# A change to a kernel

A Trainium2 kernel in raw Bass. Each change is traced through the code before it is run; then its result is given, and at the end why.

## The inputs

From the reference program:

~~~python
kernel_name = 'mk_gnn_preln_d1_gnn_r8_da53ee'
_drawn_inputs = setup_inputs
def setup_inputs(seed: int=0):
    np.random.seed(seed)
    _w = jnp.asarray
    def _rec_inputs():
        import jax
        import jax.numpy as jnp
        _gk = jax.random.key(seed)
        x = -0.000202 + 1 * jax.random.normal(jax.random.fold_in(_gk, 1), (6250, 128), jnp.float32)
        src = jax.random.randint(jax.random.fold_in(_gk, 2), (200000,), 0, 6250, jnp.int32)
        dst = jnp.minimum((6250 * jax.random.uniform(jax.random.fold_in(_gk, 3), (200000,)) ** 2.0).astype(jnp.int32), 49999)
        _o = jnp.argsort(dst, stable=True)
        src = src[_o]
        dst = dst[_o]
        return (x, src, dst)
    x, src, dst = _rec_inputs()
    def _L0_gnn_setup():
        import jax, jax.numpy as jnp
        import numpy as np
        N_NODES = 6250
        N_EDGES = 50000
        IN_DIM = 128
        HIDDEN = 128
        OUT_DIM = 128
        MIX = 4
        def _gelu(x):
            return jax.nn.gelu(x, approximate=False)
        key = jax.random.key(seed)
        ks = jax.random.split(key, 8)
        X = jax.random.normal(ks[0], (N_NODES, IN_DIM), dtype=jnp.float32)
        edge_index = jax.random.randint(ks[1], (2, N_EDGES), 0, N_NODES, dtype=jnp.int64)
        s = lambda fan_in: 1.0 / np.sqrt(fan_in)
        W1 = jax.random.uniform(ks[2], (HIDDEN, IN_DIM), jnp.float32, -s(IN_DIM), s(IN_DIM))
        b1 = jax.random.uniform(ks[3], (HIDDEN,), jnp.float32, -s(IN_DIM), s(IN_DIM))
        WA = jax.random.uniform(ks[4], (HIDDEN, HIDDEN), jnp.float32, -s(HIDDEN), s(HIDDEN))
        WB = jax.random.uniform(ks[5], (MIX, HIDDEN), jnp.float32, -s(HIDDEN), s(HIDDEN))
        W2 = jax.random.uniform(ks[6], (OUT_DIM, 2 * HIDDEN), jnp.float32, -s(2 * HIDDEN), s(2 * HIDDEN))
        b2 = jax.random.uniform(ks[7], (OUT_DIM,), jnp.float32, -s(2 * HIDDEN), s(2 * HIDDEN))
        return {'X': X, 'edge_index': edge_index, 'W1': W1, 'b1': b1, 'WA': WA, 'WB': WB, 'W2': W2, 'b2': b2}
    _L0_gnn_all = _L0_gnn_setup()
    _L0_gnn_in = {k: v for k, v in _L0_gnn_all.items() if k in ('W1', 'b1', 'WA', 'WB', 'W2', 'b2')}
    del _L0_gnn_all
    return {'x': x, 'src': src, 'dst': dst, 'L0_gnn_W1': _L0_gnn_in['W1'], 'L0_gnn_b1': _L0_gnn_in['b1'], 'L0_gnn_WA': _L0_gnn_in['WA'], 'L0_gnn_WB': _L0_gnn_in['WB'], 'L0_gnn_W2': _L0_gnn_in['W2'], 'L0_gnn_b2': _L0_gnn_in['b2']}
def setup_inputs(seed=0):
    import zlib
    import numpy as np
    out = dict(_drawn_inputs(seed))
    spreads = {}
    factors = {'L0_gnn_b1': 6.811, 'L0_gnn_WA': 8.0, 'L0_gnn_WB': 8.0}
    for name, (base, spread) in spreads.items():
        noise = np.random.default_rng([zlib.crc32(name.encode()), seed]).standard_normal(out[name].shape)
        drawn = base * np.exp(spread * noise) if base else spread * noise
        out[name] = jnp.asarray(drawn.astype(out[name].dtype))
    for name, factor in factors.items():
        out[name] = (out[name] * factor).astype(out[name].dtype)
    return out
~~~

## The kernel

This version passes the check below. Parts that the changes do not touch are left out, as marked.

~~~python
import concourse.bass as bass
from concourse import mybir
from contextlib import ExitStack
P = 128
N = 6250
E = 200000
D = 128
MIX = 4
PL = MIX + 1
SPL = 3
NT = -(-N // P)
NCH = -(-NT // 4)
# ... lines 13 to 16 left out
ET = 1568
GP = 112
GC = ET // GP
# ... lines 20 to 36 stand in the diff
TILE0 = {k: sum(TO[j] - FROM[j] for j in ORDER[:ORDER.index(k)]) for k in ORDER}
GROUP0 = {k: sum(GROUPS[j] for j in ORDER[:ORDER.index(k)]) for k in ORDER}
CTT = sum(TO[k] - FROM[k] for k in range(K))
CGG = sum(GROUPS)
EXACT = 256
# ... lines 42 to 48 stand in the diff
TG = G1 - G0
NG = TG // G
NA = N - D0 + W
R = 12
ROW = 140
# ... lines 54 to 61 stand in the diff
EV_LAST = 2 * MIX
EV_BANK = [2, 4, 5, 6]
MB = 4
EB = 6
HA = 8
HB = 4
LEAD = 16
CROW = LEAD + SPL * MIX * D
CB = 3
AB = 7
# ... lines 72 to 79 stand in the diff
CUT = 5120
CUT_TILE = 1420
CUT_GROUP = (CUT_TILE - G0) // G
# ... lines 83 to 86 left out
STEPS = ET // U
NGG = ET // G
# ... lines 89 to 91 left out
class Count:
    def __init__(self, chunk, index, number, first):
# ... lines 94 to 97 left out
        self.size = GSZ[chunk]
# ... lines 99 to 102 left out
        self.at = at
        self.unit = unit
        self.gathers = gathers
        self.counts = counts
# ... lines 107 to 109 left out
    at = [((i + 0.5) / len(part), n, x) for n, part in enumerate((a, b)) for i, x in enumerate(part)]
    return [x for _, _, x in sorted(at)]
def schedule():
    out, g0, low, tile, number = [], 0, 0, 0, 0
    for stage in range(S + 1):
# ... lines 115 to 117 left out
        mine = weave(mine, [(0, j) for j in range(low, low + LOW_GROUPS[stage])])
        low += LOW_GROUPS[stage]
        counts = []
        for c, j in mine:
            counts.append(Count(c, j, number, tile))
            number += 1
            tile += GSZ[c]
        first, last = (6 if stage == 1 else 2, NT - 3) if stage else (0, PRE)
        late, until = (0 if stage else 2), (NT - 6 if stage == S else slots)
        for q in range(slots):
            out.append(Slot(stage, q, q if stage else None,
                            [g0 + g for g in share(GATHERS[stage], q - late, until - late)],
                            [counts[i] for i in share(len(counts), q - first, last - first)]))
        g0 += GATHERS[stage]
    return out
SLOTS = schedule()
KEYS = [c.key + t for slot in SLOTS for c in slot.counts for t in range(c.size)]
CHUNK_OF = [c.chunk for slot in SLOTS for c in slot.counts for t in range(c.size)]
# ... lines 136 to 142 stand in the diff
    return (0, LOWEST) if k == 1 else (first_column(k), first_column(k) + WIDE[k])
def sum_columns(k):
    n = moving(k)[1] - moving(k)[0]
    banks = MIX if k == 1 else 2
    return [(m, n // banks * m, n // banks * (m + 1)) for m in range(banks)]
def gnn_kernel(nc, x, src_e, dst_e, dst_g, w1t, b1, wat, wbt, w2t, b2, out):
# ... lines 149 to 155 left out
    AX = mybir.AxisListType
    ctx = ExitStack()
    with ctx:
# ... lines 159 to 164 left out
        table = dram("node_table", [NN, ROW])
        parts = dram("product_parts", [P, NT, CROW], bf16)
        own = dram("own_part", [P, NT, D])
        dense_d = dram("dense_columns", [P, MIX, D0])
        rest_d = dram("gathered_columns", [P, PL, NA])
        sums_d = dram("mix_sums", [NP, NN])
        weights_d = dram("mix_weights", [WROWS, NN], bf16)
        bounds = dram("tile_bounds", [2, ET], i32)
        most_d = dram("largest_counts", [P])
        HALF = NT * PITCH[0] // 2
        ACC0 = HALF + NT * PITCH[1] // 2
        big = sb("big", [P, ACC0 + PL * NA])
        def at(first, size):
# ... lines 178 to 186 stand in the diff
        ring = q[:, RING0:RING0 + R * ROW].rearrange("p (s d) -> p s d", d=ROW)
        ring_b = q[:, RING0:RING0 + R * ROW].bitcast(bf16).rearrange("p (s d) -> p s d", d=2 * ROW)
        KEY0 = RING0 + R * ROW
        nkey_b = q[:, KEY0:KEY0 + CTT]
        KA_WORDS = -(-CTT // 2)
        key_a = q[:, KEY0 + CTT:KEY0 + CTT + KA_WORDS].bitcast(f16)
        HOT0 = KEY0 + CTT + KA_WORDS
        hot_a = q[:, HOT0:HOT0 + HA * NT * CW // 2].bitcast(bf16).rearrange("p (s n) -> p s n", s=HA)
        STAGE0 = HOT0 + HA * NT * CW // 2
        stage = q[:, STAGE0:STAGE0 + MIX * SW].rearrange("p (m n) -> p m n", m=MIX)
        sstage = sb("sstage", [NP, LOWEST])
        src_g = sb("src_g", [P, TG], i32)
        dloc_g = sb("dloc_g", [P, TG], bf16)
        base_g = sb("base_g", [1, NG], i16)
# ... lines 201 to 210 left out
        edge_t = sb("edge_t", [P, 2 * K + 2])
# ... lines 212 to 214 left out
        most_p = sb("most_p", [P, 1 + NAB])
        smax = sb("smax", [1, K])
# ... lines 217 to 222 left out
        work = pro(HALF, 12 * 512).rearrange("p (k n) -> p k n", k=12)
        z = [work[:, i, :].rearrange("p (a d) -> p a d", d=D) for i in (0, 1)]
        hn = [work[:, i, :] for i in (2, 3)]
        ht = [work[:, i, :] for i in (4, 5, 6)]
        gu = [work[:, i, :] for i in (7, 8)]
# ... lines 228 to 234 stand in the diff
        w2b_sb = pro(WORK1 + 3 * P, D)
# ... lines 236 to 245 stand in the diff
        left = pro(t0[1], TAIL[1]).rearrange("p (b x) -> p b x", b=2)
        dstg = big[0:GP, t0[2]:t0[2] + TAIL[2]].bitcast(i32).rearrange("p (c e) -> p c e", c=GC)
        gmin = big[0:GP, TAIL0 - 2 * GC:TAIL0 - GC].bitcast(i32)
# ... lines 249 to 257 stand in the diff
        row2 = pro(p0[0], PP[0]).rearrange("p (b a d) -> p b a d", b=2, a=2)
        row2_b = pro(p0[0], PP[0]).bitcast(bf16).rearrange("p (b a d) -> p b a d", b=2, a=2)
        cf = pro(p0[1], PP[1]).rearrange("p (b a m d) -> p b a m d", b=FBUFS, a=2, m=MIX)
# ... lines 261 to 263 left out
        dst_r = q[:, 0:ET].bitcast(i32)
        tmin_b = q[:, ET:2 * ET].bitcast(i32)
        src_r = q[:, 2 * ET:2 * ET + TO[K - 1]].bitcast(i32)
        assert 2 * ET + TO[K - 1] <= KEY0
# ... lines 268 to 288 stand in the diff
        dloc_a = at(GEN0 + ET, ET)
        tmin_a = at(GEN0 + 2 * ET, ET).bitcast(i32)
        low_a = at(GEN0 + 3 * ET, NGG)
        base_a = big[0:1, GEN0 + 3 * ET + NGG:GEN0 + 3 * ET + NGG + NGG // 2].bitcast(i16)
        tmax_a = q[0:1, KEY0:KEY0 + ET].bitcast(i32)
# ... lines 294 to 300 stand in the diff
        assert sum(EARLY) <= CUT - D0
        weights_e = big[0:WROWS, EARLY0:EARLY0 + EARLY[0]].bitcast(bf16)
        sums_e = at(EARLY0 + EARLY[0], EARLY[1]).rearrange("p (m a) -> p m a", m=NP)
# ... lines 304 to 309 left out
        assert L2 + WROWS * NL // 2 <= KEY0
        LATE = [(slice(0, LATE_COLS[0]), slice(0, SPLIT), slice(0, SPLIT)),
# ... lines 312 to 318 stand in the diff
        assert KEY0 + 16 * D <= E1 and KEY0 + 2 * ET + P <= E1
        ps = ctx.enter_context(nc.psum_tensor("ps", [P, 8, 512], f32))
# ... lines 321 to 340 left out
        keys_ready = sem("keys_ready")
# ... lines 342 to 367 left out
        row_stored = [sem(f"row_stored{i}") for i in range(2)]
        own_ready = sem("own_ready")
# ... lines 370 to 376 stand in the diff
        masks_ready = sem("masks_ready")
        group_summed = sem("group_summed")
# ... lines 379 to 384 left out
        cbuf_loaded = [sem(f"cbuf_loaded{i}") for i in range(CB)]
# ... lines 386 to 427 left out
        def group_psum(g, c0, c1):
            first = SLOT * (g % 2)
            return ps[:, GBANKS[g // 2 % 2], first + c0:first + c1]
        block = ctx.enter_context(nc.Block())
        def tiles(c):
            return range(4 * c, min(4 * c + 4, NT))
        def cols(c):
# ... lines 435 to 443 stand in the diff
        assert sorted(a for e in ETILES for a in range(*e)) == list(range(NT))
        def agg(c, m0, m1):
            a0, a1 = ETILES[c]
            if a0 < DT:
                return dn[:, m0:m1, P * a0:P * a1]
            return acc[:, m0:m1, P * a0 - D0:P * a1 - D0]
        def weights_of(c):
            a0, a1 = ETILES[c]
            if c < FIRST_LATE:
                return weights_e[:, P * a0 - SPLIT:P * a1 - SPLIT]
            first = P * a0 if P * a0 < SPLIT else SPLIT + P * a0 - CUT
            return weights_l[:, first:first + P * (a1 - a0)]
# ... lines 456 to 462 left out
        def flagged(eng):
            eng.wait_ge(flag_ready, 1)
# ... lines 465 to 471 stand in the diff
        def _(sp):
            sp.dma_start(x_sb[:, XQ[0]:XQ[1], :], x[:, XQ[0]:XQ[1], :]).then_inc(ld_x[0], 16)
# ... lines 474 to 483 left out
            sp.dma_start(src_r, src_e[:, 0:TO[K - 1]]).then_inc(ld_edges, 16)
            sp.dma_start(src_g[:, :], src_e[:, G0:G1]).then_inc(ld_src_g, 16)
            sp.wait_ge(bounds_ready, 2)
            sp.dma_start(bounds[0, :].rearrange("(p c) -> p c", c=GC), gmin).then_inc(st_bounds, 16)
            sp.dma_start(bounds[1, :].rearrange("(p c) -> p c", c=GC), gmax).then_inc(st_bounds, 16)
            sp.wait_ge(st_bounds, 32)
            sp.dma_start(tmin_b, bounds[0:1, :].to_broadcast([P, ET])).then_inc(ld_base, 16)
# ... lines 491 to 517 left out
            sp.wait_ge(keys_ready, 1)
            for u in range(S * NT):
# ... lines 520 to 523 left out
                if u >= CB:
                    sp.wait_ge(unit_done, u - CB + 1)
                sp.dma_start(cbuf[:, u % CB, :], parts[:, a, :]).then_inc(cbuf_loaded[u % CB], 16)
                if (s, a) in KEY_AT:
                    k = KEY_AT[s, a]
                    dst_k, src_k, tmin_k = raw(k)[0:3]
                    sp.wait_ge(keys_ready, KEYED[k] - 1)
                    if s >= 2:
                        sp.wait_ge(dense_stored, 32 * (s - 1))
                    sp.dma_start(dst_k, dst_e[:, FROM[k]:TO[k]]).then_inc(ld_raw, 16)
                    sp.dma_start(src_k, src_e[:, FROM[k]:TO[k]]).then_inc(ld_raw, 16)
                    sp.dma_start(tmin_k, bounds[0:1, FROM[k]:TO[k]].to_broadcast([P, TO[k] - FROM[k]])).then_inc(ld_raw, 16)
                if s >= 2 and a == 4:
                    k = K + 1 - s
                    sp.wait_ge(evacuated, EV * (s - 1))
                    sp.dma_start(dense_d[:, :, EDGE[k]:EDGE[k + 1]], stage[:, :, 0:WIDE[k]]).then_inc(dense_stored, 16)
                    sp.dma_start(sums_d[:, EDGE[k]:EDGE[k + 1]], sstage[:, 0:WIDE[k]]).then_inc(dense_stored, 16)
# ... lines 541 to 547 stand in the diff
                    sp.wait_ge(unit_done, NT * (S - 1) + freed)
                    sp.dma_start(x_own[:, o0:o1, :], own[:, o0:o1, :]).then_inc(own_loaded[i], 16)
                if s == S and a == 9:
                    sp.wait_ge(dense_stored, 32 * (S - 1))
                    sp.dma_start(w2a_sb, w2t[:, 0, :]).then_inc(ld_w2a, 16)
                    sp.wait_ge(added, CUT_GROUP)
                    sp.dma_start(sums_d[:, D0:CUT], acc[0:NP, MIX, 0:CUT - D0]).then_inc(early_sums_stored, 16)
                if s == S and a == 13:
                    sp.wait_ge(early_sums_stored, 16)
                    sp.dma_start(sums_e, sums_d[:, SPLIT:CUT].rearrange("r (p a) -> p r a", a=NE_))\
                        .then_inc(early_sums_loaded, 16)
                if s == S and a == 23:
                    sp.wait_ge(early_weights_ready, 1)
                    sp.dma_start(weights_d[:, SPLIT:CUT].rearrange("r (p a) -> p r a", a=NE_),
                                 parts_e.rearrange("p m s a -> p (m s) a")).then_inc(early_weights_stored, 16)
                if s == S and a == 28:
                    sp.wait_ge(early_weights_stored, 16)
                    sp.dma_start(weights_e, weights_d[:, SPLIT:CUT]).then_inc(early_weights_loaded, 16)
                if s == S and a == 18:
                    sp.wait_ge(counted, CTT)
                    sp.wait_ge(hot_b_ready, -(-CTT // HB))
                    sp.dma_start(tmin_r, bounds[0:1, :]).then_inc(rows_loaded, 16)
                    sp.dma_start(tmax_r, bounds[1:2, :]).then_inc(rows_loaded, 16)
                    sp.wait_ge(most_ready, NAB + 1)
                    sp.dma_start(most_d.rearrange("(p a) -> p a", a=1), most_p[:, NAB:NAB + 1]).then_inc(most_stored, 16)
# ... lines 573 to 575 left out
                if s == S and a >= 8 and (a - 8) % 6 == 0 and (a - 8) // 6 < S - 1:
                    k = K - 1 - (a - 8) // 6
                    if a == 8:
                        sp.wait_ge(dense_stored, 32 * (S - 1))
                    sp.dma_start(dn[:, :, EDGE[k]:EDGE[k + 1]], dense_d[:, :, EDGE[k]:EDGE[k + 1]]).then_inc(dn_loaded, 16)
            with sp.If(flagged(sp) >= 1):
                sp.wait_ge(unit_done, S * NT)
                sp.wait_ge(evacuated, EV * (S - 1) + EV_LAST)
                sp.wait_ge(added, NG)
                sp.wait_ge(dn_loaded, 16 * (S - 1))
                sp.wait_ge(early_weights_loaded, 16)
                sp.wait_ge(ga_ready, NGELU)
# ... lines 588 to 591 left out
                sp.dma_start(tmin_a, bounds[0:1, :].to_broadcast([P, ET])).then_inc(ld_general, 16)
                sp.dma_start(tmax_a, bounds[1:2, :]).then_inc(ld_general, 16)
                sp.wait_ge(general_gelu, MIX)
                sp.dma_start(dense_d, acc_g[:, 0:MIX, 0:D0]).then_inc(general_stored, 16)
                sp.dma_start(rest_d, acc_g[:, :, D0:NACC]).then_inc(general_stored, 16)
                sp.dma_start(sums_d[:, 0:CUT], acc_g[0:NP, MIX, 0:CUT]).then_inc(general_stored, 16)
                sp.wait_ge(general_stored, 48)
                sp.dma_start(dn, dense_d).then_inc(general_loaded, 16)
                sp.dma_start(acc, rest_d).then_inc(general_loaded, 16)
                sp.dma_start(sstage[:, 0:LOWEST], sums_d[:, 0:LOWEST]).then_inc(general_loaded, 16)
# ... lines 602 to 608 left out
                sp.dma_start(x_own, own).then_inc(general_loaded, 16)
                sp.wait_ge(general_loaded, 96)
            sp.wait_ge(unit_done, S * NT)
            def store_out(c):
                a0, a1 = ETILES[c]
                sp.wait_ge(res_ready, c + 1)
                sp.dma_start(out[:, a0:a1, :], res[:, c % 2, 0:a1 - a0, :]).then_inc(res_stored[c % 2], 16)
            sp.wait_ge(added, NG)
            sp.dma_start(sums_d[:, CUT:NN], acc[0:NP, MIX, CUT - D0:NN - D0]).then_inc(late_sums_stored, 16)
            sp.wait_ge(evacuated, EV * (S - 1) + EV_LAST)
            sp.dma_start(sums_d[:, 0:LOWEST], sstage[:, 0:LOWEST]).then_inc(late_sums_stored, 16)
# ... lines 620 to 639 left out
        def _(pool):
# ... lines 641 to 652 left out
            for k in range(K + 1):
                pool.memset(edge_t[:, k:k + 1], float(EDGE[k])).then_inc(smalls, 1)
            for k in range(K):
                pool.memset(edge_t[:, K + 2 + k:K + 3 + k], float(EDGE[k + 1] - CWS[k])).then_inc(smalls, 1)
            pool.memset(edge_t[:, K + 1:K + 2], float(RSQRT_BITS)).then_inc(smalls, 1)
            pool.memset(shifts[:, 0:1], 1).then_inc(smalls, 1)
            pool.memset(shifts[:, 1:2], P.bit_length() - 1).then_inc(smalls, 1)
            pool.memset(row_b[:, :, :, TP:2 * ROW], 0.0).then_inc(row_set, 1)
            pool.wait_ge(row_set, 1)
            pool.memset(row_b[:, :, :, TP:TP + 1], 1.0).then_inc(row_set, 1)
            pool.memset(big[:, ACC0:ACC0 + POOL_ZEROS], 0.0).then_inc(early_zeroed, 1)
            pool.wait_ge(ld_b2, 16)
            pool.wait_ge(row_set, 2)
            for c in range(NCH + 4):
# ... lines 667 to 671 left out
                if c >= 4:
# ... lines 673 to 676 left out
                    def part(s):
                        return row_b[:, b % 2, 0:k, TP + 1 + MIX * s:TP + 1 + MIX * (s + 1)]
                    pool.wait_ge(t_copied, b + 1)
                    pool.tensor_copy(part(0), t).then_inc(t_high, 1)
                    pool.wait_ge(t_high, b + 1)
                    pool.wait_ge(t_split, b)
                    pool.tensor_tensor(rest, t, part(0), ALU.subtract).then_inc(t_left, 1)
                    pool.wait_ge(t_left, b + 1)
                    pool.tensor_copy(part(1), rest).then_inc(t_mid, 1)
                    pool.wait_ge(t_mid, b + 1)
                    pool.tensor_tensor(part(2), rest, part(1), ALU.subtract).then_inc(t_split, 1)
            pool.wait_ge(row_stored[0], 16 * ((NCH + 1) // 2))
            pool.wait_ge(row_stored[1], 16 * (NCH // 2))
            pool.wait_ge(ld_src_g, 16)
            pool.wait_ge(keys_ready, 1)
            pool.wait_ge(own_stored, 16 * NCH)
# ... lines 693 to 700 stand in the diff
                ).then_inc(gathered[t % R], 16)
            pool.wait_ge(dense_stored, 32 * (S - 1))
            pool.memset(unit, 0.0).then_inc(chosen, 1)
# ... lines 704 to 728 left out
        def _(act):
# ... lines 730 to 737 left out
            def clear(b, a0, a1, c0=0):
                rows = at(b * HALF + a0 * PITCH[b] // 2, (a1 - a0) * PITCH[b] // 2)
                rows = rows.rearrange("p (a n) -> p a n", n=PITCH[b] // 2)[:, :, c0 // 2:]
                nc.scalar.activation(rows, zero_w[:, 0:1, None].to_broadcast([P, a1 - a0, (PITCH[b] - c0) // 2]),
                                     ACT.Copy).then_inc(counts_clear[b], 1)
            def wipe(first, size):
                nc.scalar.activation(at(first, size), zero_w[:, 0:1].to_broadcast([P, size]),
                                     ACT.Copy).then_inc(late_zeroed, 1)
# ... lines 746 to 793 left out
            act.wait_ge(keys_ready, 1)
            batches = -(-CTT // HB)
            def hot_batch(b):
# ... lines 797 to 799 left out
                act.wait_ge(keys_ready, max(KEYED[CHUNK_OF[HB * b + i]] for i in range(n)))
# ... lines 801 to 825 left out
            for i, slot in enumerate(SLOTS):
                for c in slot.counts:
# ... lines 828 to 830 left out
            for i, slot in enumerate(SLOTS):
                s = slot.stage
                k = K - s
                if s >= 2 and slot.at == 0:
                    b = k + 1
                    act.wait_ge(unit_done, NT * (s - 1))
# ... lines 837 to 846 stand in the diff
                if i == 0:
                    act.wait_ge(row_stored[0], 16 * ((NCH + 1) // 2))
# ... lines 849 to 854 stand in the diff
                    high_parts(slot.at // 2 + 1)
                if s == 0 and slot.at % 2 == 1:
                    h = slot.at // 2
                    act.wait_ge(rest_made, h + 1)
                    nc.scalar.activation(c3[:, h % PBUFS, 0:pair_size(h), LEAD + MIX * D:LEAD + 2 * MIX * D],
                                         cf[:, h % FBUFS, 0:pair_size(h), :, :].rearrange("p a m d -> p a (m d)"),
                                         ACT.Copy).then_inc(part_mid, 1)
                if s == S and slot.at >= 12 and slot.at % 3 == 0 and (slot.at - 12) // 3 < NGELU:
                    c = GELU[(slot.at - 12) // 3]
                    act.wait_ge(added, CUT_GROUP)
                    nc.scalar.activation(agg(c, 0, MIX), agg(c, 0, MIX), ACT.Gelu).then_inc(ga_ready, 1)
                if s == 1 and slot.at == 0:
                    act.wait_ge(part_lo, HALVES)
                    for i in range(PBUFS):
                        act.wait_ge(parts_stored[i], 16 * len(range(i, HALVES, PBUFS)))
                    for a0 in range(0, NT, AB):
                        clear(0, a0, a0 + AB)
# ... lines 872 to 878 stand in the diff
            evacuate(1, dn)
            with act.If(flagged(act) >= 1):
                def step(i, n):
                    for j in range(GPS):
                        act.wait_ge(group_summed, GPS * n + (NG - GPS) + j + 1)
# ... lines 884 to 891 left out
            act.wait_ge(added, NG)
            for c in range(NE + 1):
                if 1 <= c <= len(GELU) - NGELU:
                    b = GELU[NGELU + c - 1]
                    nc.scalar.activation(agg(b, 0, MIX), agg(b, 0, MIX), ACT.Gelu).then_inc(ga_ready, 1)
                if c < NE:
                    b = c
                    a0, a1 = ETILES[b]
# ... lines 900 to 904 left out
                if c >= 1:
                    b = c - 1
                    a0, a1 = ETILES[b]
# ... lines 908 to 914 left out
        def _(v):
# ... lines 916 to 921 left out
            def moments(a0, a1):
                part = x_part(a0 // 4)
                v.wait_ge(ld_x[part], 16)
# ... lines 925 to 951 left out
            def chunk_keys(k, dst, src, first, low, out_of, s7, done_sem):
                g, ng, n = GSZ[k], GROUPS[k], TO[k] - FROM[k]
# ... lines 954 to 977 left out
            def gather_keys():
                link(nc.vector.tensor_reduce(low_g, tmin_b[:, G0:G1].rearrange("p (j t) -> p j t", t=G),
                                             axis=AX.X, op=ALU.min))
# ... lines 981 to 988 left out
            v.wait_ge(smalls, 2 * K + 4)
# ... lines 990 to 993 left out
            for c in range(NCH + 3):
# ... lines 995 to 1002 left out
                if c == 1:
                    v.wait_ge(ld_dstg, 16)
                    nc.vector.tensor_reduce(gmin, dstg, axis=AX.X, op=ALU.min).then_inc(bounds_ready, 1)
                    nc.vector.tensor_reduce(gmax, dstg, axis=AX.X, op=ALU.max).then_inc(bounds_ready, 1)
# ... lines 1007 to 1015 left out
                if c == 9:
                    v.wait_ge(first_keys, 2)
                    chained()
                    nc.vector.memset(done[:, :], 0.0).then_inc(keys_ready, 1)
# ... lines 1020 to 1033 left out
                if c in DVE_ZEROS:
                    n = (DZ1 - DZ0) // len(DVE_ZEROS) + 1
                    i0, i1 = DVE_ZEROS[c]
                    nc.vector.memset(big[:, DZ0 + n * i0:min(DZ0 + n * i1, DZ1)], 0.0).then_inc(late_zeroed, 1)
# ... lines 1038 to 1045 left out
            def make_eq(g):
                if g >= EB:
                    v.wait_ge(group_summed, g - EB + 2)
# ... lines 1049 to 1052 left out
            def make_mask(g):
                s = G * g % R
                for t in range(G):
                    v.wait_ge(gathered[s + t], 16 * (G * g // R + 1))
                if g >= MB:
                    v.wait_ge(group_summed, g - MB + 1)
# ... lines 1059 to 1063 left out
            def add_group(g):
                v.wait_ge(group_summed, min(g + 2 - g % 2, NG))
                if g == 0:
                    v.wait_ge(late_zeroed, ZEROED)
# ... lines 1068 to 1072 left out
            def add_counts(c):
                k = c.chunk
                v.wait_ge(counted, c.first + c.size)
                if c.index == 0:
                    v.wait_ge(counts_clear[half(k)], count_wait(k))
# ... lines 1078 to 1084 left out
            def hots(c):
                n = NT * CWS[c.chunk]
                for t in range(c.size):
                    ct = c.first + t
                    if ct >= HA:
                        v.wait_ge(counted, ct - HA + 1)
                    nc.vector.tensor_scalar(hot_a[:, ct % HA, 0:n], iota_a[:, 0:n], key_a[:, c.key + t:c.key + t + 1],
                                            None, ALU.is_equal).then_inc(hot_a_ready, 1)
            def make_weights(sums, part, ready, link, chained):
# ... lines 1094 to 1110 left out
                nc.vector.tensor_tensor(part[:, :, 2, :], rest, part[:, :, 1, :], ALU.subtract).then_inc(ready, 1)
# ... lines 1112 to 1164 left out
            def prepare_counts(number):
# ... lines 1166 to 1168 left out
                if c.index == 0:
                    v.wait_ge(keys_ready, KEYED[c.chunk])
                cell = GROUP0[c.chunk] + c.index
                starts_c[c.number] = column(regs_c[c.number % 4], base_c[:, cell:cell + 1],
                                            WIDE[c.chunk] - CWS[c.chunk])
# ... lines 1174 to 1179 left out
            for i, slot in enumerate(SLOTS):
                s = slot.stage
                if (s, slot.at - KEY_LAG) in KEY_AT:
                    k = KEY_AT[s, slot.at - KEY_LAG]
                    v.wait_ge(ld_raw, 48 * (KEYED[k] - 1))
                    chunk_keys(k, *raw(k), keys_ready)
                if s >= 2 and slot.at == 1:
                    b = K - s + 1
                    v.wait_ge(evacuated, EV * (s - 1))
                    nc.vector.tensor_reduce(smax[:, b:b + 1], sstage[0:1, 0:WIDE[b]], axis=AX.X, op=ALU.max)\
                        .then_inc(sums_checked, 1)
# ... lines 1191 to 1197 stand in the diff
                    nc.vector.tensor_reduce(most_p[:, NAB:NAB + 1], most_p[:, 0:NAB], axis=AX.X, op=ALU.max)\
                        .then_inc(most_ready, 1)
                if i + 1 < len(SLOTS):
# ... lines 1201 to 1205 left out
                for c in slot.counts:
# ... lines 1207 to 1222 left out
                if s == 0 and slot.at % 2 == 1:
                    h = slot.at // 2
                    v.wait_ge(part_mid, h + 1)
                    nc.vector.tensor_tensor(c3[:, h % PBUFS, 0:pair_size(h), LEAD + 2 * MIX * D:CROW],
                                            cf[:, h % FBUFS, 0:pair_size(h), :, :].rearrange("p a m d -> p a (m d)"),
                                            c3[:, h % PBUFS, 0:pair_size(h), LEAD + MIX * D:LEAD + 2 * MIX * D],
                                            ALU.subtract).then_inc(part_lo, 1)
                if s == S and slot.at == 20:
                    v.wait_ge(early_sums_loaded, 16)
                    make_weights(sums_e, parts_e, early_weights_ready, link, chained)
                if s == S and slot.at == 24:
                    check_bounds()
            for g in pending_g:
                add_group(g)
            v.wait_ge(most_loaded, 16)
            link(nc.vector.tensor_reduce(marks[:, 6:7], most_r, axis=AX.X, op=ALU.max))
            chained()
            for m, least in enumerate((CW, CW, W, 1, 1, EXACT, EXACT)):
                link(nc.vector.tensor_scalar(marks[:, m:m + 1], marks[:, m:m + 1], float(least), None, ALU.is_ge))
            chained()
            nc.vector.tensor_reduce(flag[:, :], marks[:, 0:7], axis=AX.X, op=ALU.max).then_inc(flag_ready, 1)
            with v.If(flagged(v) >= 1):
# ... lines 1245 to 1248 left out
                v.wait_ge(ga_ready, NGELU)
                for i in range(len(OWN)):
                    v.wait_ge(own_loaded[i], 16)
                v.wait_ge(added, NG)
                nc.vector.memset(big[:, 0:PL * NACC], 0.0).then_inc(cleared, 1)
# ... lines 1254 to 1265 left out
                nc.vector.tensor_reduce(span[:, :], wide_a, axis=AX.X, op=ALU.max).then_inc(general_ready, 1)
# ... lines 1267 to 1269 left out
                with v.Fori(0, PASSES) as w:
                    with v.If(widest >= w * W):
                        with v.Fori(0, STEPS) as i:
# ... lines 1273 to 1275 left out
                            def add(j):
                                v.wait_ge(group_summed, GPS * n + NG + j + 1)
                                v.wait_ge(added, GPS * n + NG + j)
# ... lines 1279 to 1282 left out
                            for j in range(GPS):
# ... lines 1284 to 1287 left out
                                for t in range(G):
                                    s = G * j + t
                                    v.wait_ge(gathered[s], 16 * n + 16 * len(range(s, TG, R)) + 16)
                                v.wait_ge(eq_ready, GPS * n + NG + j + 1)
# ... lines 1292 to 1314 left out
            for c in range(NE + 1):
                if c < NE:
                    k = P * (ETILES[c][1] - ETILES[c][0])
                    if c in GELU:
                        v.wait_ge(ga_ready, GELU.index(c) + 1)
# ... lines 1320 to 1337 left out
        def _(pe):
# ... lines 1339 to 1393 left out
            def sum_group(o, b, e, s):
# ... lines 1395 to 1400 left out
                last.then_inc(group_summed, 1)
# ... lines 1402 to 1415 left out
            for slot in SLOTS:
# ... lines 1417 to 1424 left out
                if s == 0:
                    for c in slot.counts:
                        count(c)
                        fill(1 + c.number % 2)
                if s >= 1:
                    k, a = K - s, slot.unit
                    u = NT * (s - 1) + a
                    c0, c1 = moving(k)
                    n = c1 - c0
                    sums = {m: (d0, d1) for m, d0, d1 in sum_columns(k)}
                    cb = cbuf[:, u % CB, :]
                    for m in range(MIX):
                        for i in share(len(slot.counts), m, MIX):
                            count(slot.counts[i])
                        if m == 0:
                            pe.wait_ge(cbuf_loaded[u % CB], 16 * (u // CB + 1))
                            if a == 0:
                                pe.wait_ge(counts_added, BUILT[s])
                        if a == 0 and s >= 2:
# ... lines 1444 to 1455 stand in the diff
                    for j in range(GPS):
                        pe.wait_ge(masks_ready, GPS * n + NG + j + 1)
# ... lines 1458 to 1463 left out
            pe.wait_ge(added, NG)
            for c in range(NE + 2):
                if c < NE:
                    a0, a1 = ETILES[c]
                    if c == FIRST_LATE:
# ... lines 1469 to 1479 left out
                if c >= 2:
                    b = c - 2
                    a0, a1 = ETILES[b]
                    pe.wait_ge(own_loaded[next(i for i, (o0, o1) in enumerate(OWN) if o0 <= a0 and a1 <= o1)], 16)
# ... lines 1484 to 1526 left out
~~~

## The check

Each version is built for the chip and then run in the instruction-level simulator with its race detector on. The run must end, and the outputs must be finite and agree with the reference within bounds. A version can fail by a data race, a semaphore race, a deadlock, NaN or inf, wrong values, a read of memory that it has not written, or a refusal by the build. The simulator fills memory that was never written with NaN and refuses most reads of bytes that still belong to an earlier tile.

## Change 1, to the kernel above

~~~diff
--- before.py
+++ after.py
@@ -20,17 +20,17 @@
 PAD_DST = 1 << 20
 EPS = 1e-5
 RSQRT_BITS = 0x5F3759DF
-EDGE = [0, 100, 400, 698, 996, 1294, 1536]
+EDGE = [0, 72, 344, 614, 884, 1152]
 K = len(EDGE) - 1
 WIDE = [EDGE[k + 1] - EDGE[k] for k in range(K)]
-FROM = [0, 190, 388, 516, 617, 705]
-TO = [204, 404, 528, 630, 717, 781]
-GSZ = [4, 2, 2, 2, 2, 1]
-CWS = [6, 6, 8, 10, 10, 6]
+FROM = [0, 160, 360, 482, 580]
+TO = [176, 374, 496, 596, 678]
+GSZ = [4, 2, 2, 2, 1]
+CWS = [6, 6, 8, 10, 6]
 CW = max(CWS)
 S = K - 1
 LOWEST = EDGE[2]
-PITCH = [max(WIDE[2::2]), LOWEST]
+PITCH = [max(LOWEST, max(EDGE[1] + w for w in WIDE[1::2])), max(WIDE[2::2])]
 SW = max(WIDE[2:])
 GROUPS = [(TO[k] - FROM[k]) // GSZ[k] for k in range(K)]
 ORDER = list(range(K - 1, -1, -1))
@@ -42,7 +42,7 @@
 GUARD = 8192.0
 D0 = EDGE[K]
 DT = D0 // P
-G0 = 768
+G0 = 664
 G1 = 1564
 G = 2
 W = 24
@@ -54,8 +54,9 @@
 TP = 2 * (D + MIX)
 NP = 1 + SPL * MIX
 SLOT = PL * W
-KEYED = {K - 1: 1, K - 2: 1, K - 3: 2, 0: 3, K - 4: 4, K - 5: 5}
-KEY_AT = {(1, 2): K - 3, (1, 18): 0, (2, 18): K - 4, (3, 18): K - 5}
+KEYED = {K - 1: 1, K - 2: 1, K - 3: 2, 0: 3, K - 4: 4}
+KEY_AT = {(1, 2): K - 3, (1, 18): 0, (2, 18): K - 4}
+KEY_SETS = max(KEYED.values())
 KEY_LAG = 8
 AHEAD = 2
 EV = MIX + 2
@@ -72,8 +73,8 @@
 NAB = NT // AB
 WROWS = MIX * SPL
 PRE = 2 * HALVES
-GATHERS = [50, 52, 76, 78, 78, 64]
-LOW_GROUPS = [0, 0, 24, 22, 5, 0]
+GATHERS = [68, 98, 98, 88, 98]
+LOW_GROUPS = [0, 0, 28, 16, 0]
 assert sum(GATHERS) == NG and len(GATHERS) == S + 1 and DT * P == D0
 assert sum(LOW_GROUPS) == GROUPS[0] and len(LOW_GROUPS) == S + 1
 SPLIT = 512
@@ -136,7 +137,7 @@
 COUNTS = [c for slot in SLOTS for c in slot.counts]
 BUILT = [sum(len(slot.counts) for slot in SLOTS if slot.stage < s) for s in range(S + 1)]
 def half(k):
-    return k % 2 if k else 1
+    return (k + 1) % 2 if k else 0
 def first_column(k):
     return EDGE[1] if k % 2 else 0
 def moving(k):
@@ -178,9 +179,11 @@
             return big[:, first:first + size]
         counts = [at(b * HALF, NT * PITCH[b] // 2).bitcast(bf16).rearrange("p (a n) -> p a n", n=PITCH[b]) for b in (0, 1)]
         acc = at(ACC0, PL * NA).rearrange("p (m n) -> p m n", m=PL)
-        dn = at(0, MIX * D0).rearrange("p (m n) -> p m n", m=MIX)
-        assert MIX * D0 <= HALF and NT * D <= ACC0 - HALF
-        QW = CB * CROW // 2 + R * ROW + CTT + -(-CTT // 2) + HA * NT * CW // 2 + MIX * SW
+        dn = at(HALF, MIX * D0).rearrange("p (m n) -> p m n", m=MIX)
+        assert MIX * D0 <= ACC0 - HALF and NT * D <= HALF
+        STAGE_WORDS = max(MIX * SW, max(5 * (TO[k] - FROM[k]) + GROUPS[k] for k in range(K)),
+                          3 * max(TO[k] - FROM[k] for k in range(K)) + NG)
+        QW = CB * CROW // 2 + R * ROW + CTT + -(-CTT // 2) + HA * NT * CW // 2 + STAGE_WORDS
         q = sb("q", [P, QW])
         cbuf = q[:, 0:CB * CROW // 2].bitcast(bf16).rearrange("p (b x) -> p b x", b=CB)
         RING0 = CB * CROW // 2
@@ -228,7 +231,11 @@
         gh = [work[:, i, :] for i in (9, 10)]
         stats = work[:, 11, 0:6 * NT].rearrange("p (a s) -> p a s", s=6)
         newton = work[:, 11, 6 * NT:7 * NT]
-        WORK1 = HALF + 12 * 512
+        assert HALF + 12 * 512 <= ACC0
+        TAIL = [2 * 4 * ROW, 32, GC * P]
+        TAIL0 = ACC0 + PL * NA - sum(TAIL)
+        WORK_WORDS = 5 * P + 3 * NT
+        WORK1 = TAIL0 - 2 * GC - WORK_WORDS
         ident = pro(WORK1, P)
         w1_sb = pro(WORK1 + P, D)
         wa_sb = pro(WORK1 + 2 * P, D)
@@ -236,10 +243,7 @@
         b2_sb = pro(WORK1 + 4 * P, D)
         rstd = pro(WORK1 + 5 * P, NT)
         mv = pro(WORK1 + 5 * P + NT, 2 * NT).rearrange("p (a s) -> p a s", s=2)
-        assert WORK1 + 5 * P + 3 * NT <= ACC0 and NT * D <= HALF
         x_sb = pro(0, NT * D).rearrange("p (a d) -> p a d", d=D)
-        TAIL = [2 * 4 * ROW, 32, GC * P]
-        TAIL0 = ACC0 + PL * NA - sum(TAIL)
         t0 = [TAIL0 + sum(TAIL[:i]) for i in range(len(TAIL))]
         row = pro(t0[0], TAIL[0]).rearrange("p (b a d) -> p b a d", b=2, a=4)
         row_b = pro(t0[0], TAIL[0]).bitcast(bf16).rearrange("p (b a d) -> p b a d", b=2, a=4)
@@ -249,9 +253,9 @@
         gmax = big[0:GP, TAIL0 - GC:TAIL0].bitcast(i32)
         POOL_ZEROS = 10400
         DVE_ZEROS = {10: (0, 1), 12: (1, 2), 14: (2, 3)}
-        DZ0, DZ1 = ACC0 + POOL_ZEROS, TAIL0 - 2 * GC
-        FREE_ROW = -(-(WORK1 + 5 * P + 3 * NT - HALF) // (PITCH[1] // 2))
-        ZEROED = 3 + len(DVE_ZEROS)
+        DZ0, DZ1 = ACC0 + POOL_ZEROS, WORK1
+        FREE_ROW = -(-12 * 512 // (PITCH[1] // 2))
+        ZEROED = 4 + len(DVE_ZEROS)
         PP = [2 * 2 * ROW, FBUFS * 2 * MIX * D, PBUFS * 2 * CROW // 2]
         p0 = [HALF - sum(PP[i:]) for i in range(len(PP))]
         assert p0[0] >= 0
@@ -268,21 +272,21 @@
         S0 = max(TO[k] - FROM[k] for k in range(K))
         def raw(k):
             n, ng = TO[k] - FROM[k], GROUPS[k]
-            assert 5 * n + ng <= MIX * SW
+            assert 5 * n + ng <= STAGE_WORDS
             at = [STAGE0 + n * i for i in range(3)] + [STAGE0 + 3 * n, STAGE0 + 3 * n + ng, STAGE0 + 4 * n + ng]
             size = [n, n, n, ng, n, n]
             views = [q[:, a:a + z] for a, z in zip(at, size)]
             return [x.bitcast(i32) if i in (0, 1, 2, 5) else x for i, x in enumerate(views)]
         scr = [q[:, STAGE0 + S0 * i:STAGE0 + S0 * (i + 1)] for i in range(3)]
         low_g = q[:, STAGE0 + 3 * S0:STAGE0 + 3 * S0 + NG]
-        assert 3 * S0 + NG <= MIX * SW
+        assert 3 * S0 + NG <= STAGE_WORDS
         tmin_r = q[0:1, KEY0:KEY0 + ET].bitcast(i32)
         tmax_r = q[0:1, KEY0 + ET:KEY0 + 2 * ET].bitcast(i32)
         most_r = q[0:1, KEY0 + 2 * ET:KEY0 + 2 * ET + P]
-        assert KEY0 + 2 * ET + P <= STAGE0 + MIX * SW
+        assert KEY0 + 2 * ET + P <= STAGE0 + STAGE_WORDS
         FR = max(CGG, NG)
-        frow = [big[0:1, MIX * D0 + FR * i:MIX * D0 + FR * (i + 1)] for i in range(2)]
-        assert MIX * D0 + 2 * FR <= HALF
+        frow = [big[0:1, HALF + MIX * D0 + FR * i:HALF + MIX * D0 + FR * (i + 1)] for i in range(2)]
+        assert MIX * D0 + 2 * FR <= ACC0 - HALF
         acc_g = at(0, PL * NACC).rearrange("p (m n) -> p m n", m=PL)
         GEN0 = PL * NACC
         src_a = at(GEN0, ET).bitcast(i32)
@@ -294,7 +298,7 @@
         wide_a = q[0:1, KEY0 + ET:KEY0 + ET + NGG].bitcast(i32)
         assert GEN0 + 3 * ET + NGG + NGG // 2 <= ACC0 + PL * NA
         idx = src_g[:, 0:U]
-        x_own = at(HALF, NT * D).rearrange("p (a d) -> p a d", d=D)
+        x_own = at(0, NT * D).rearrange("p (a d) -> p a d", d=D)
         EARLY0 = ACC0 + MIX * NA
         NE_, NL = EARLY_COLS, sum(LATE_COLS)
         EARLY = [P * NE_ // 2, NP * NE_, WROWS * NE_ // 2]
@@ -312,7 +316,7 @@
                 (slice(LATE_COLS[0], NL), slice(CUT, NN), slice(SPLIT, P * NL))]
         res = q[:, KEY0:KEY0 + 8 * D].rearrange("p (b a d) -> p b a d", b=2, a=4)
         fa = [q[:, KEY0 + 8 * D + 4 * P * i:KEY0 + 8 * D + 4 * P * (i + 1)] for i in (0, 1)]
-        E1 = STAGE0 + MIX * SW - MIX * P // 2 - P - D
+        E1 = STAGE0 + STAGE_WORDS - MIX * P // 2 - P - D
         choose = q[0:WROWS, E1:E1 + MIX * P // 2].bitcast(bf16).rearrange("p (m n) -> p m n", m=MIX)
         unit = q[:, E1 + MIX * P // 2:E1 + MIX * P // 2 + P]
         w2a_sb = q[:, E1 + MIX * P // 2 + P:E1 + MIX * P // 2 + P + D]
@@ -370,7 +374,7 @@
         own_added = sem("own_added")
         own_stored = sem("own_stored")
         OWN = [(0, 16), (16, 32), (32, NT)]
-        OWN_AT = [18, 28, 39]
+        OWN_AT = [18, 28, 41]
         own_loaded = [sem(f"own_loaded{i}") for i in range(len(OWN))]
         gathered = [sem(f"gathered{i}") for i in range(R)]
         eq_ready = sem("eq_ready")
@@ -435,9 +439,10 @@
             return slice(512 * c, 512 * c + P * len(tiles(c)))
         def x_part(c):
             return next(i for i in range(XP) if 4 * c < XQ[i + 1])
-        ETILES = [(a, a + 4) for a in (12, 16, 20, 24, 28, 32, 36, 4, 8)] + [(40, 44), (44, 48), (0, 4), (48, NT)]
+        ETILES = [(a, a + 4) for a in (12, 16, 20, 24, 28, 32, 36, 4)] + [(DT, 12), (8, DT)]
+        FIRST_LATE = len(ETILES)
+        ETILES += [(40, 44), (44, 48), (0, 4), (48, NT)]
         NE = len(ETILES)
-        FIRST_LATE = 9
         GELU = [c for c in range(NE) if ETILES[c][0] >= DT]
         NGELU = len([c for c in GELU if c < FIRST_LATE])
         assert sorted(a for c in range(FIRST_LATE) for a in range(*ETILES[c])) == list(range(SPLIT // P, CUT // P))
@@ -465,7 +470,7 @@
             return eng.value_load(flag[0:1, 0:1], min_val=0, max_val=1)
         def count_wait(k):
             if k == 0:
-                return 2
+                return NAB
             r = (K - 1 - k) // 2
             return (2 if k % 2 == (K - 1) % 2 else NAB) + NAB * r
         @block.sync
@@ -541,7 +546,7 @@
                 if s == S and a in OWN_AT:
                     i = OWN_AT.index(a)
                     o0, o1 = OWN[i]
-                    freed = -(-o1 * D // (PITCH[1] // 2))
+                    freed = -(-o1 * D // (PITCH[0] // 2))
                     assert freed + CB <= a
                     sp.wait_ge(own_stored, 16 * NCH)
                     sp.wait_ge(most_ready, NAB)
@@ -693,8 +698,8 @@
             for t in range(TG):
                 if t == 2:
                     pool.memset(c3[:, :, :, 0:LEAD], 0.0).then_inc(lead_zeroed, 1)
-                if t >= R and t % G == 0:
-                    pool.wait_ge(group_summed, (t - R) // G + 1)
+                if t >= R and t % (2 * G) == 0:
+                    pool.wait_ge(group_summed, min((t - R) // G + 2, NG))
                 pool.indirect_dma_start(
                     out=ring[:, t % R, :], out_offset=None, in_=table,
                     in_offset=bass.IndirectOffsetOnAxis(ap=src_g[:, t:t + 1], axis=0),
@@ -837,10 +842,10 @@
                     if s >= 3:
                         act.wait_ge(dense_stored, 32 * (s - 2))
                         act.wait_ge(sums_checked, s - 2)
-                    act.wait_ge(keys_ready, min(s + 1, 5))
+                    act.wait_ge(keys_ready, min(s + 1, KEY_SETS))
                     evacuate(b, stage)
                     if b >= 3:
-                        clear(b % 2, NT - AB, NT, first_column(b))
+                        clear(half(b), NT - AB, NT, first_column(b))
                 while made < batches and first_slot[made] <= i + 2:
                     hot_batch(made)
                     made += 1
@@ -849,6 +854,7 @@
                     act.wait_ge(row_stored[1], 16 * (NCH // 2))
                     act.wait_ge(t_split, NCH)
                     wipe(t0[0], TAIL[0] + TAIL[1])
+                    wipe(WORK1, WORK_WORDS)
                 if s == 0 and slot.at == 0:
                     high_parts(0)
                 if s == 0 and slot.at % 2 == 0 and slot.at // 2 + 1 < HALVES:
@@ -872,7 +878,7 @@
                 if s >= 1 and k >= 3 and slot.at % AB == 2 and slot.at > AB:
                     a1 = AB * (slot.at // AB)
                     act.wait_ge(unit_done, NT * (s - 1) + a1)
-                    clear(k % 2, a1 - AB, a1, first_column(k))
+                    clear(half(k), a1 - AB, a1, first_column(k))
             act.wait_ge(unit_done, NT * S)
             act.wait_ge(dense_stored, 32 * (S - 1))
             act.wait_ge(sums_checked, S - 1)
@@ -1191,7 +1197,7 @@
                 if s == S and slot.at % 2 == 0 and slot.at // 2 < NAB:
                     b = slot.at // 2
                     v.wait_ge(counts_added, CGG)
-                    nc.vector.tensor_reduce(most_p[:, b:b + 1], counts[1][:, AB * b:AB * b + AB, :], axis=AX.XY,
+                    nc.vector.tensor_reduce(most_p[:, b:b + 1], counts[0][:, AB * b:AB * b + AB, :], axis=AX.XY,
                                             op=ALU.max).then_inc(most_ready, 1)
                 if s == S and slot.at == 2 * NAB:
                     v.wait_ge(most_ready, NAB)
@@ -1444,12 +1450,12 @@
                             pe.wait_ge(evacuated, EV * (s - 2) + EV_BANK[m])
                         for part in range(SPL):
                             last = nc.tensor.matmul(ps[:, 3 + m, 0:n], cb[:, LEAD + P * (MIX * part + m):LEAD + P * (MIX * part + m + 1)],
-                                                    counts[k % 2][:, a, c0:c1], start=(a == 0 and part == 0),
+                                                    counts[half(k)][:, a, c0:c1], start=(a == 0 and part == 0),
                                                     stop=(a == NT - 1 and part == SPL - 1))
                             if m in sums and part == 0:
                                 d0, d1 = sums[m]
                                 nc.tensor.matmul(ps[:, 3 + m, n:n + d1 - d0], cb[:, 0:P],
-                                                 counts[k % 2][:, a, c0 + d0:c0 + d1], start=False, stop=False)
+                                                 counts[half(k)][:, a, c0 + d0:c0 + d1], start=False, stop=False)
                     last.then_inc(unit_done, 1)
             with pe.If(flagged(pe) >= 1):
                 def step(i, n):
~~~

### Trace

**Step 1. Hunks in order.**
- Constants: six dense chunks become five. EDGE, FROM, TO, GSZ, CWS and PITCH change.
- G0 goes 768→664. KEYED and KEY_AT lose an entry, and KEY_SETS is new.
- GATHERS and LOW_GROUPS are redrawn.
- `half(k)` is flipped.
- `dn` moves to HALF. STAGE_WORDS sizes the end of `q`.
- WORK1 moves to the tail of `big`. DZ1, FREE_ROW and ZEROED follow.
- The asserts of raw, low_g and most_r now use STAGE_WORDS; frow, x_own and E1 are rebased.
- OWN_AT[2] goes 39→41. ETILES and FIRST_LATE are rebuilt.
- count_wait(0), freed, the Pool ring wait, the evacuation wait and the clears change. `wipe(WORK1, ...)` is added.
- The `most_p` source and the matmul operands follow the halves.

**Step 2. Derived numbers.** K=5, S=4, WIDE=[72,272,270,270,268], LOWEST=344, PITCH=[344,270], D0=1152, DT=9. GROUPS=[44,107,68,57,98], so CGG=374 and CTT=738. TG=900 and NG=450. GATHERS sums to 450 and LOW_GROUPS to 44, so both asserts hold. NA=5122.

**Step 3. Space.** HALF=8428, ACC0=15043 and `big`=40653 words, against 40791 before. STAGE_WORDS=max(1080,1177,1092)=1177 and QW=8252, against 8432. sstage loses 56 words; src_g, dloc_g and base_g gain 104+52+26. The printed net is negative. `MIX*D0`=4608<=6615, 6272<=8428, 14572<=15043, 7272<=E1=7740 and 3814<=KEY0=4008 all hold.

**Step 4. Do count columns collide between halves?** Chunks 4 and 2 use half 1 from column 0. Chunks 3 and 1 use half 0 from column 72, ending at 342 and 344. Chunk 0 takes columns 0..72 of half 0. The clear for k=3 starts at column 72, so chunk 0, built in stages 2 and 3, survives. The full-width clear of half 0 in stage 1 gives counts_clear[0]=7, which is count_wait(0)=NAB. For k=2 the wait is 9: two initial, six in slots, one at stage 2's start. For k=1 it is 14, reached at stage 3's start. The widest PSUM row that the unit matmuls write is 344+86=430 columns, inside 512.

**Step 5. Keys.** keys_ready goes to 1, then 2, 3, 4. Stage evacuations wait 3, 4 and `min(5, KEY_SETS)`=4. Leaving 5 would have hung, and the new name closes it. Chunk 1's keys come at stage 2 slot 26, before stage 3 needs them.

**Step 6. Stage aliases.** tmax_r now ends at 7144, past STAGE0=7075, a new overlap. Its DMA is issued by SP at a==18, after SP passed `sp.wait_ge(dense_stored, 32 * (S - 1))` at a==8. The last stage reader has then finished. raw(1) reaches 8252, into w2a_sb; the same wait comes after the stage 4 evacuation, which waited for keys_ready 4.

**Step 7. x_own and dn.** freed=12, 24, 37; adding CB gives 15<=18, 27<=28, 40<=41. The loads wait for unit_done and most_ready, so both readers of counts[0] are covered. dn lies in half 1, whose last matmul read is unit 147; at a==8 SP has waited past that. frow ends at 5508<=6615.

**Step 8. Wiping WORK1.** The regions 15043..25443, 25443..36894 and 36894..37681 adjoin. One more increment matches ZEROED's 3→4. The last readers of b2_sb and ident are in lines left out. The wipe stands behind t_split NCH and the row stores, which is not a complete printed proof.

**Step 9. Pool ring.** At t=12 Pool waits for 2 groups, covering ring slots 0..3, and issues tiles 12..15. At t=896 it waits for 444. The six-group ring leaves four groups in flight, so this wait feeds itself.

**Step 10. ETILES.** The early list covers tiles 4..40 with (9,12) and (8,9), none straddling DT. FIRST_LATE=10, NE=14, NGELU=8, with early gelus at slots 12..33.

**Step 11. Who satisfies `added` at CUT_GROUP?** G0 moved, so CUT_GROUP=(1420-664)//2=378; before it was 326. SP runs, at s==S and a==9, `sp.wait_ge(added, CUT_GROUP)` inside the loop that issues cbuf loads. Only loads for a=0..9 are out when SP stops there. In the passing code stages 0..4 held 50+52+76+78+78=334 groups, more than 326, so the wait needed nothing from the last stage. Now stages 0..3 hold 68+98+98+88=352, which is 26 short.

**Step 12. Can PE supply those 26 before it needs unit 10?** Stage 4 spreads 98 groups over NT-6=43 slots. `share` is left out; an even floor split gives these totals:
- after slot 0: 352+2=354
- after slot 9: 352+22=374
- after slot 10: 352+25=377
- after slot 11: 352+27=379

Group 377, the 378th, belongs to slot 11. PE's loop walks the slots in order. In slot 10 its unit waits `pe.wait_ge(cbuf_loaded[u % CB], 16 * (u // CB + 1))` with u=157. That load follows SP's a==9 block.

**Step 13. Closing the circle.** SP waits for added>=378. DVE's add_group(376) waits for `group_summed, min(g + 2 - g % 2, NG)`=378, and so does add_group(377), so added stops at 376. PE reaches 377 at most if its sums precede the unit in slot 10, and then waits for cbuf 157. SP would issue that load only after its wait. No other engine issues cbuf loads. The escape would be PE summing at least a slot ahead of its units, or a differently rounded share; lines 1402 to 1424 are left out. AHEAD=2 is printed, but its use is not. The DVE lead in masks does not help, since `added` needs PE's sum.

**Step 14. Other waits on CUT_GROUP.** ACT's first gelu at slot 12 waits for the same value, but it does not supply cbuf. SP is the only blocking member.

**Step 15. Weighing.** The halves, clears, keys, aliases and space close. The wipe of WORK1 is a possible race with hidden readers. The stronger fault is the SP wait for 378 groups placed before the load of unit 10, while only 352 groups precede the stage and about 374 to 377 are reachable. It does not depend on timing, only on the unseen slot order. The forecast is a hang in the last stage, with SP, PE and DVE waiting on one another.

Verdict before the run: it deadlocks (chance of passing: 20 in 100).

### Result

The version deadlocked.

~~~text
DeadlockException: Deadlock detected!
simulate(): machine quiescent with 48 timeline(s) still parked — deadlock:
  core 0 I-19823: parked on SemWait { wait: SyncWait { sync_type: semaphore, id: 174, ant_name: Some("group_summed"), wait_mode: sem_ge_imm, wait_value: Some(378), wait_reg: None }, receive_overhead_ns: 11 }
  core 0 I-29079: parked on SemWait { wait: SyncWait { sync_type: semaphore, id: 182, ant_name: Some("cbuf_loaded1"), wait_mode: sem_ge_imm, wait_value: Some(848), wait_reg: None }, receive_overhead_ns: 29 }
~~~

## Trying a fix

Steps 11 to 13 found it: `cbuf_loaded1` at 848 is `u`=157, unit 10, and 378 is CUT_GROUP, though the shortened message names no engine. Stages 0 to 3 must supply 378 groups. Redrawing GATHERS keeps the early store's place; moving SP's wait would rest on hidden lags.

~~~diff
--- before.py
+++ after.py
@@ -74,5 +74,5 @@
 WROWS = MIX * SPL
 PRE = 2 * HALVES
-GATHERS = [68, 98, 98, 88, 98]
+GATHERS = [68, 104, 104, 104, 70]
 LOW_GROUPS = [0, 0, 28, 16, 0]
 assert sum(GATHERS) == NG and len(GATHERS) == S + 1 and DT * P == D0
~~~

Stages 0 to 3 now hold 68+104+104+104=380 groups, two above CUT_GROUP, and the total stays 450. SP's wait at a==9 then needs no unit beyond those already loaded, even if DVE adds a slot late. Stages 1 to 3 average about 2.1 groups a slot, below the 2.3 of the failing last stage. The remaining risk is a fault hidden behind the hang: the wipe of WORK1, the moved `x_own` and `dn`, or the new ETILES order. Chance of passing: 71 in 100.

The patched version passed the check.

The pass confirms that the hang is gone; the patched version was not run on a chip. In the message 378 is a wait on `group_summed`, as in add_group(376) and add_group(377), and only equals CUT_GROUP; SP's wait for `added` is not among the two printed lines and is read from the code. How late DVE adds a group stands in lines left out. The patch cures the fault and gives up only the redrawn spread of groups, with the total kept. "Stages 0 to 3 must supply 378 groups" is too strong: PE can sum last-stage groups before it needs unit 10, and DVE can add them in pairs. SP's `added` wait, placed later, is another place to mend.

## Why change 1 failed

The rule comes from the code: a semaphore wait never ends when an increment that it still needs depends on work queued behind that wait. Here SP waited for `added` at 378 ahead of the load of unit 10, and PE could not sum the 378th group without that load. Before the change, 334 groups ahead of the last stage against a CUT_GROUP of 326 protected the same block. The Trainium skill's "Debugging Trainium Hangs" lists unsatisfiable waits as a cause of hangs, so a chip would hang too (not run).

The trace in hindsight. The forecast of a hang was right, and steps 11 to 13 decided it. Steps 12 and 13 rested on the left-out `share` and PE slot order; the message settles that PE parks before unit 10 of the last stage.

One index slips in step 7: "last matmul read is unit 147" should be u = 146 in the numbering that step 12 uses, where stage 3 covers 98 to 146. The conclusion stands.

The `WORK1` wipe doubted in step 8 is untouched in the patched version, which passed, so it drew no objection there. That does not prove it on a chip.

To carry over. When work is redistributed among stages or a threshold such as CUT_GROUP moves, recount how much is finished before each in-order queue's wait, and check that nothing issued behind that wait is needed to reach its value.
